# Deepening the software pipeline by one step: products, move, top-MLP and tail schedule shifted, variance-sum and scale reordered on Vector and Scalar

A Trainium2 kernel in raw Bass, reviewed for correctness before it was run.

## The reference

~~~python
import numpy as np
import jax
import jax.numpy as jnp
def _softmax(x, axis=-1):
    return jax.nn.softmax(x, axis=axis)
def _gelu(x):
    return jax.nn.gelu(x, approximate=True)
def _silu(x):
    return jax.nn.silu(x)
def _sigmoid(x):
    return jax.nn.sigmoid(x)
def _layernorm(x, axis=-1, eps=1e-05):
    m = jnp.mean(x, axis=axis, keepdims=True)
    v = jnp.var(x, axis=axis, keepdims=True)
    return (x - m) / jnp.sqrt(v + eps)
def _scatter_add(tgt, idx, src, axis=0):
    return tgt.at[idx].add(src)
def _segment_sum(src, seg, n):
    return jax.ops.segment_sum(src, seg, n)
kernel_name = 'mk_dlrm_tower_d1_rec_r8_f7c4b3'
def setup_inputs(seed: int=0):
    np.random.seed(seed)
    _w = jnp.asarray
    def _rec_inputs():
        import jax
        import jax.numpy as jnp
        _tk = jax.random.key(seed)
        ids = jnp.stack([jax.random.randint(jax.random.fold_in(_tk, 200 + f), (2048,), 0, v, jnp.int32) for f, v in enumerate([12500, 1250, 125000, 12500, 1000, 12500, 1000, 12500, 125000, 1000, 1000, 1000, 1000, 125000, 12500, 1250, 1000, 1250, 1250, 12500, 12500, 1000, 12500, 1000, 1250, 1250])], axis=1)
        tbl_0 = 0.05 * jax.random.normal(jax.random.fold_in(_tk, 500 + 0), (12500, 64), jnp.float32)
        tbl_1 = 0.05 * jax.random.normal(jax.random.fold_in(_tk, 500 + 1), (1250, 64), jnp.float32)
        tbl_2 = 0.05 * jax.random.normal(jax.random.fold_in(_tk, 500 + 2), (125000, 64), jnp.float32)
        tbl_3 = 0.05 * jax.random.normal(jax.random.fold_in(_tk, 500 + 3), (12500, 64), jnp.float32)
        tbl_4 = 0.05 * jax.random.normal(jax.random.fold_in(_tk, 500 + 4), (1000, 64), jnp.float32)
        tbl_5 = 0.05 * jax.random.normal(jax.random.fold_in(_tk, 500 + 5), (12500, 64), jnp.float32)
        tbl_6 = 0.05 * jax.random.normal(jax.random.fold_in(_tk, 500 + 6), (1000, 64), jnp.float32)
        tbl_7 = 0.05 * jax.random.normal(jax.random.fold_in(_tk, 500 + 7), (12500, 64), jnp.float32)
        tbl_8 = 0.05 * jax.random.normal(jax.random.fold_in(_tk, 500 + 8), (125000, 64), jnp.float32)
        tbl_9 = 0.05 * jax.random.normal(jax.random.fold_in(_tk, 500 + 9), (1000, 64), jnp.float32)
        tbl_10 = 0.05 * jax.random.normal(jax.random.fold_in(_tk, 500 + 10), (1000, 64), jnp.float32)
        tbl_11 = 0.05 * jax.random.normal(jax.random.fold_in(_tk, 500 + 11), (1000, 64), jnp.float32)
        tbl_12 = 0.05 * jax.random.normal(jax.random.fold_in(_tk, 500 + 12), (1000, 64), jnp.float32)
        tbl_13 = 0.05 * jax.random.normal(jax.random.fold_in(_tk, 500 + 13), (125000, 64), jnp.float32)
        tbl_14 = 0.05 * jax.random.normal(jax.random.fold_in(_tk, 500 + 14), (12500, 64), jnp.float32)
        tbl_15 = 0.05 * jax.random.normal(jax.random.fold_in(_tk, 500 + 15), (1250, 64), jnp.float32)
        tbl_16 = 0.05 * jax.random.normal(jax.random.fold_in(_tk, 500 + 16), (1000, 64), jnp.float32)
        tbl_17 = 0.05 * jax.random.normal(jax.random.fold_in(_tk, 500 + 17), (1250, 64), jnp.float32)
        tbl_18 = 0.05 * jax.random.normal(jax.random.fold_in(_tk, 500 + 18), (1250, 64), jnp.float32)
        tbl_19 = 0.05 * jax.random.normal(jax.random.fold_in(_tk, 500 + 19), (12500, 64), jnp.float32)
        tbl_20 = 0.05 * jax.random.normal(jax.random.fold_in(_tk, 500 + 20), (12500, 64), jnp.float32)
        tbl_21 = 0.05 * jax.random.normal(jax.random.fold_in(_tk, 500 + 21), (1000, 64), jnp.float32)
        tbl_22 = 0.05 * jax.random.normal(jax.random.fold_in(_tk, 500 + 22), (12500, 64), jnp.float32)
        tbl_23 = 0.05 * jax.random.normal(jax.random.fold_in(_tk, 500 + 23), (1000, 64), jnp.float32)
        tbl_24 = 0.05 * jax.random.normal(jax.random.fold_in(_tk, 500 + 24), (1250, 64), jnp.float32)
        tbl_25 = 0.05 * jax.random.normal(jax.random.fold_in(_tk, 500 + 25), (1250, 64), jnp.float32)
        _rk = jax.random.fold_in(_tk, 7)
        r_dense_t = 7.22013e-05 + 1.00017 * jax.random.normal(jax.random.fold_in(_rk, 101), (2048, 256), jnp.float32)
        W_top1 = 0.0360844 * jax.random.normal(jax.random.fold_in(_tk, 801), (768, 512), jnp.float32)
        W_top2 = 0.0441942 * jax.random.normal(jax.random.fold_in(_tk, 802), (512, 256), jnp.float32)
        W_top3 = 0.0625 * jax.random.normal(jax.random.fold_in(_tk, 803), (256, 1), jnp.float32)
        b_top1 = jnp.zeros((512,), jnp.float32)
        b_top2 = jnp.zeros((256,), jnp.float32)
        return (r_dense_t, ids, tbl_0, tbl_1, tbl_2, tbl_3, tbl_4, tbl_5, tbl_6, tbl_7, tbl_8, tbl_9, tbl_10, tbl_11, tbl_12, tbl_13, tbl_14, tbl_15, tbl_16, tbl_17, tbl_18, tbl_19, tbl_20, tbl_21, tbl_22, tbl_23, tbl_24, tbl_25, W_top1, b_top1, W_top2, b_top2, W_top3)
    r_dense_t, ids, tbl_0, tbl_1, tbl_2, tbl_3, tbl_4, tbl_5, tbl_6, tbl_7, tbl_8, tbl_9, tbl_10, tbl_11, tbl_12, tbl_13, tbl_14, tbl_15, tbl_16, tbl_17, tbl_18, tbl_19, tbl_20, tbl_21, tbl_22, tbl_23, tbl_24, tbl_25, W_top1, b_top1, W_top2, b_top2, W_top3 = _rec_inputs()
    def _L0_rec_setup():
        import jax, jax.numpy as jnp
        import numpy as np
        EPS = 1e-05
        NI = 33
        TRIL_I, TRIL_J = np.tril_indices(NI, k=-1)
        def layer_norm(x, g, b):
            m = jnp.mean(x, axis=-1, keepdims=True)
            v = jnp.mean(jnp.square(x - m), axis=-1, keepdims=True)
            return (x - m) * jax.lax.rsqrt(v + EPS) * g + b
        key = jax.random.key(seed)
        ks = jax.random.split(key, 8)
        B, D_DENSE, N_SP, D_SP = (4096, 256, 26, 64)
        E, PROJ, MAXD, NFLAT = (128, 32, 512, 528)
        dense_t = jax.random.normal(ks[0], (B, D_DENSE), dtype=jnp.float32)
        sparse_t = jax.random.normal(ks[1], (B, N_SP, D_SP), dtype=jnp.float32)
        Wd = jax.random.normal(ks[2], (E, D_DENSE), dtype=jnp.float32) / np.sqrt(D_DENSE)
        Ws = jax.random.normal(ks[3], (E, D_SP), dtype=jnp.float32) / np.sqrt(D_SP)
        Wsi = jax.random.normal(ks[4], (PROJ, N_SP), dtype=jnp.float32) / np.sqrt(N_SP)
        Wl = jax.random.normal(ks[5], (MAXD, NFLAT), dtype=jnp.float32) / np.sqrt(NFLAT)
        gd = jnp.ones((E,), jnp.float32)
        bd = jnp.zeros((E,), jnp.float32)
        gs = jnp.ones((E,), jnp.float32)
        bs = jnp.zeros((E,), jnp.float32)
        gsi = jnp.ones((PROJ,), jnp.float32)
        bsi = jnp.zeros((PROJ,), jnp.float32)
        gl = jnp.ones((MAXD,), jnp.float32)
        bl = jnp.zeros((MAXD,), jnp.float32)
        return {'dense_t': dense_t, 'sparse_t': sparse_t, 'Wd': Wd, 'gd': gd, 'bd': bd, 'Ws': Ws, 'gs': gs, 'bs': bs, 'Wsi': Wsi, 'gsi': gsi, 'bsi': bsi, 'Wl': Wl, 'gl': gl, 'bl': bl, 'dims_in_use': 384}
    _L0_rec_all = _L0_rec_setup()
    _L0_rec_in = {k: v for k, v in _L0_rec_all.items() if k in ('Wd', 'gd', 'bd', 'Ws', 'gs', 'bs', 'Wsi', 'gsi', 'bsi', 'Wl', 'gl', 'bl')}
    del _L0_rec_all
    return {'r_dense_t': r_dense_t, 'ids': ids, 'tbl_0': tbl_0, 'tbl_1': tbl_1, 'tbl_2': tbl_2, 'tbl_3': tbl_3, 'tbl_4': tbl_4, 'tbl_5': tbl_5, 'tbl_6': tbl_6, 'tbl_7': tbl_7, 'tbl_8': tbl_8, 'tbl_9': tbl_9, 'tbl_10': tbl_10, 'tbl_11': tbl_11, 'tbl_12': tbl_12, 'tbl_13': tbl_13, 'tbl_14': tbl_14, 'tbl_15': tbl_15, 'tbl_16': tbl_16, 'tbl_17': tbl_17, 'tbl_18': tbl_18, 'tbl_19': tbl_19, 'tbl_20': tbl_20, 'tbl_21': tbl_21, 'tbl_22': tbl_22, 'tbl_23': tbl_23, 'tbl_24': tbl_24, 'tbl_25': tbl_25, 'W_top1': W_top1, 'b_top1': b_top1, 'W_top2': W_top2, 'b_top2': b_top2, 'W_top3': W_top3, 'L0_rec_Wd': _L0_rec_in['Wd'], 'L0_rec_gd': _L0_rec_in['gd'], 'L0_rec_bd': _L0_rec_in['bd'], 'L0_rec_Ws': _L0_rec_in['Ws'], 'L0_rec_gs': _L0_rec_in['gs'], 'L0_rec_bs': _L0_rec_in['bs'], 'L0_rec_Wsi': _L0_rec_in['Wsi'], 'L0_rec_gsi': _L0_rec_in['gsi'], 'L0_rec_bsi': _L0_rec_in['bsi'], 'L0_rec_Wl': _L0_rec_in['Wl'], 'L0_rec_gl': _L0_rec_in['gl'], 'L0_rec_bl': _L0_rec_in['bl']}
def reference(r_dense_t, ids, tbl_0, tbl_1, tbl_2, tbl_3, tbl_4, tbl_5, tbl_6, tbl_7, tbl_8, tbl_9, tbl_10, tbl_11, tbl_12, tbl_13, tbl_14, tbl_15, tbl_16, tbl_17, tbl_18, tbl_19, tbl_20, tbl_21, tbl_22, tbl_23, tbl_24, tbl_25, W_top1, b_top1, W_top2, b_top2, W_top3, L0_rec_Wd, L0_rec_gd, L0_rec_bd, L0_rec_Ws, L0_rec_gs, L0_rec_bs, L0_rec_Wsi, L0_rec_gsi, L0_rec_bsi, L0_rec_Wl, L0_rec_gl, L0_rec_bl):
    import jax
    import jax.numpy as jnp
    def _L0_rec_ref(dense_t, sparse_t, Wd, gd, bd, Ws, gs, bs, Wsi, gsi, bsi, Wl, gl, bl, dims_in_use):
        import jax, jax.numpy as jnp
        import numpy as np
        EPS = 1e-05
        NI = 33
        TRIL_I, TRIL_J = np.tril_indices(NI, k=-1)
        def layer_norm(x, g, b):
            m = jnp.mean(x, axis=-1, keepdims=True)
            v = jnp.mean(jnp.square(x - m), axis=-1, keepdims=True)
            return (x - m) * jax.lax.rsqrt(v + EPS) * g + b
        x = layer_norm(dense_t @ Wd.T, gd, bd)
        y = layer_norm(jnp.einsum('bnd,ed->bne', sparse_t, Ws), gs, bs)
        y = jnp.einsum('bne,pn->bep', y, Wsi)
        y = layer_norm(y, gsi, bsi)
        y = jnp.swapaxes(y, 1, 2)
        T = jnp.concatenate([x[:, None, :], y], axis=1)
        Z = jnp.einsum('bnd,bmd->bnm', T, T)
        Zflat = Z[:, TRIL_I, TRIL_J]
        out = layer_norm(Zflat @ Wl.T, gl, bl)
        maxd = out.shape[-1]
        mask = (jnp.arange(maxd) < dims_in_use).astype(out.dtype)
        return out * mask
    e = jnp.stack([tbl_0[ids[:, 0]], tbl_1[ids[:, 1]], tbl_2[ids[:, 2]], tbl_3[ids[:, 3]], tbl_4[ids[:, 4]], tbl_5[ids[:, 5]], tbl_6[ids[:, 6]], tbl_7[ids[:, 7]], tbl_8[ids[:, 8]], tbl_9[ids[:, 9]], tbl_10[ids[:, 10]], tbl_11[ids[:, 11]], tbl_12[ids[:, 12]], tbl_13[ids[:, 13]], tbl_14[ids[:, 14]], tbl_15[ids[:, 15]], tbl_16[ids[:, 16]], tbl_17[ids[:, 17]], tbl_18[ids[:, 18]], tbl_19[ids[:, 19]], tbl_20[ids[:, 20]], tbl_21[ids[:, 21]], tbl_22[ids[:, 22]], tbl_23[ids[:, 23]], tbl_24[ids[:, 24]], tbl_25[ids[:, 25]]], axis=1)
    z = _L0_rec_ref(r_dense_t, e, L0_rec_Wd, L0_rec_gd, L0_rec_bd, L0_rec_Ws, L0_rec_gs, L0_rec_bs, L0_rec_Wsi, L0_rec_gsi, L0_rec_bsi, L0_rec_Wl, L0_rec_gl, L0_rec_bl, 384)
    z = z.reshape(z.shape[0], -1)
    h = jnp.concatenate([z, r_dense_t], axis=1)
    h = jnp.maximum(h @ W_top1 + b_top1, 0.0)
    h = jnp.maximum(h @ W_top2 + b_top2, 0.0)
    y = h @ W_top3
    return y
_drawn_inputs = setup_inputs
def setup_inputs(seed=0):
    import zlib
    import numpy as np
    out = dict(_drawn_inputs(seed))
    spreads = {'b_top1': (0.0, 0.1),
     'b_top2': (0.0, 0.1),
     'L0_rec_gd': (1.0, 0.6),
     'L0_rec_bd': (0.0, 0.8),
     'L0_rec_gs': (1.0, 0.6),
     'L0_rec_bs': (0.0, 0.1),
     'L0_rec_gsi': (1.0, 0.2),
     'L0_rec_bsi': (0.0, 0.1),
     'L0_rec_gl': (1.0, 0.2),
     'L0_rec_bl': (0.0, 0.1)}
    factors = {}
    for name, (base, spread) in spreads.items():
        noise = np.random.default_rng([zlib.crc32(name.encode()), seed]).standard_normal(out[name].shape)
        drawn = base * np.exp(spread * noise) if base else spread * noise
        out[name] = jnp.asarray(drawn.astype(out[name].dtype))
    for name, factor in factors.items():
        out[name] = (out[name] * factor).astype(out[name].dtype)
    return out
~~~

## The kernel before

This version passed the check below.

Parts that the change does not touch are left out, as marked.

~~~python
from contextlib import ExitStack
import numpy as np
import concourse.bass as bass
from concourse import mybir
F32 = mybir.dt.float32
I32 = mybir.dt.int32
ALU = mybir.AluOpType
ACT = mybir.ActivationFunctionType
AX = mybir.AxisListType
P = 128
B = 2048
NS = 26
D = 64
E = 128
PR = 32
MAXD = 512
KEEP = 384
DD = 256
H1, H2 = 512, 256
EPS = 1e-5
UNIT = 128
NU = B // UNIT
BLK = 64
TILES = BLK * NS // P
COLS = 2 * D
SUP = 256
NSUP = B // SUP
GRP = 16
ZC = PR + 2
C0 = 2
CZ = C0 + ZC
SLOTS = 6
SPAN = ((0, 11, 2, 2), (11, 23, 4, 2), (23, 32, 6, 0))
BASE = (0, 22, 70)
QS = 8
KT1 = (KEEP + DD) // P
EB = 3
DB = 4
GROUPS = ((0, 4), (4, 7), (7, 10), (10, 13))
PIECES = ((0, 2), (2, 4), (4, 6))
HALVES = ((0, 2), (2, 4)), ((4, 6), (6, 7)), ((7, 9), (9, 10)), ((10, 12), (12, 13))
WIDE = 2
TILE = PR * WIDE
ROUNDS = ((0, 4), (4, 8))
NR = len(ROUNDS)
def first_sample(t):
    return P * t // NS
def mix_pieces(h):
    out = []
    for t in range(GRP * NS * h // P, (GRP * NS * (h + 1) - 1) // P + 1):
        lo = max(GRP * h, first_sample(t))
        hi = min(GRP * (h + 1) - 1, (P * t + P - 1) // NS)
        out.append((t, lo, hi - lo + 1))
    return out
TURN_AT, GRAM_AT, SCALE_AT, MIX_AT, PROJ_AT, CHAIN_AT, PROD_AT, ZOUT_AT = 1, 1, 1, 2, 2, 2, 3, 3
XCOL_AT, SUMCOL_AT, MOVE_AT, FLAT_AT, TURNZ_AT, GAINZ_AT = 2, 3, 6, 8, 11, 12
TOP1_AT, TOP2_AT, TOP3_AT = (17, 18, 19), 23, 24
LAST = NSUP - 1
TAIL = 8 * LAST + 7
LAST1_AT, LAST2_AT, LAST3_AT = (TAIL + 6, TAIL + 7), (TAIL + 7, TAIL + 8), (TAIL + 8, TAIL + 9)
RELU1_AT, RELU2_AT = (TAIL + 7, TAIL + 8), (TAIL + 8, TAIL + 9)
STEPS = TAIL + 11
def chunk(s, lag):
    c = s - lag
    return (c // 4, c % 4) if 0 <= c < 4 * NU else None
def unit(s, lag):
    c = s - lag
    return c // 4 if c >= 0 and c % 4 == 0 and c // 4 < NU else None
def sup(s, lag):
    c = s - lag
    return c // 8 if c >= 0 and c % 8 == 0 and c // 8 < NSUP else None
def x_of(s, part):
    if s == part:
        return 0
    i = sup(s, part - 4)
    return i if i else None
def top1_of(s, part):
    if s == TAIL + (3, 3, 4)[part]:
        return LAST - 1
    j = sup(s, TOP1_AT[part])
    return j if j is not None and j < LAST - 1 else None
def top2_of(s):
    if s == TAIL + 5:
        return LAST - 1
    j = sup(s, TOP2_AT)
    return j if j is not None and j < LAST - 1 else None
def top3_of(s):
    if s == TAIL + 6:
        return LAST - 1
    j = sup(s, TOP3_AT)
    return j if j is not None and j < LAST - 1 else None
def col_of(s, lag):
    if s == lag:
        return 0
    u = unit(s, lag - 1)
    return u if u else None
def flat_of(s):
    if s > TAIL:
        return {TAIL + 1: (NU - 2, (0,)), TAIL + 2: (NU - 2, (1, 2)), TAIL + 5: (NU - 1, (0, 1, 2))}.get(s)
    for piece in range(3):
        u = unit(s, FLAT_AT + piece)
        if u is not None:
            return u, (piece,)
    return None
def turn_z_of(s):
    if s > TAIL:
        return {TAIL + 3: NU - 2, TAIL + 6: NU - 1}.get(s)
    return unit(s, TURNZ_AT)
def gains_z_of(s):
    if s > TAIL + 1:
        return {TAIL + 5: NU - 2, TAIL + 7: NU - 1}.get(s)
    return unit(s, GAINZ_AT)
def half_of(s, steps):
    return steps.index(s) if s in steps else None
def dlrm(nc, x_in, out):
    with ExitStack() as ctx:
        def sb(name, shape, dt=F32):
            return ctx.enter_context(nc.sbuf_tensor(name, shape, dt))
        def ps(name):
            return ctx.enter_context(nc.psum_tensor(name, [P, 512], F32))
        def sem(name):
            return ctx.enter_context(nc.semaphore(name))
        ids = sb("ids", [P, NU * 2 * TILES], I32)
        row0 = sb("row0", [P, 2 * TILES], I32)
        eye = sb("eye", [P, P])
        ones = sb("ones", [P, P])
        epsc = sb("epsc", [P, 1])
        wt2 = sb("wt2", [P, E])
        gsb = sb("gsb", [P, E])
        wc2 = sb("wc2", [P, P])
        gram_w = sb("gram_w", [P, P])
        proj = sb("proj", [P, E])
        mixrows = sb("mixrows", [P, TILES, PR])
        mixmask = sb("mixmask", [P, TILES, 6])
        mix_w = sb("mix_w", [P, TILES, 6, PR])
        cvec = sb("cvec", [P, PR])
        biasc = sb("biasc", [P, PR])
        small = sb("small", [P, 24])
        vecs = sb("vecs", [P, 21])
        gscol, gdcol, bdcol, gpcol, bpcol = (vecs[:, c:c + 1] for c in range(5))
        bscol, growcol = vecs[:, 5:6], vecs[:, 20:21]
        glc, blc = vecs[:, 6:9], vecs[:, 9:12]
        b1c, b2c, w3c = vecs[:, 12:16], vecs[:, 16:18], vecs[:, 18:20]
        gq = sb("gq", [P, SLOTS])
        bq = sb("bq", [P, QS])
        wdt = sb("wdt", [P, 2, E])
        wz = sb("wz", [P, SLOTS, MAXD])
        w1 = sb("w1", [P, KT1, H1])
        w2 = sb("w2", [P, 4, H2])
        sel = sb("sel", [P, 4, P])
        emb = sb("emb", [P, EB, TILES, COLS])
        embt = sb("embt", [P, 2, 512])
# ... lines 153 to 169 left out
        zn = sb("zn", [P, KEEP])
        part = sb("part", [P, MAXD])
        hst = sb("hst", [P, 6])
        hmv = sb("hmv", [P, 2])
# ... lines 174 to 195 left out
        turned, embt_ok, grammed, prod_ok = sem("turned"), sem("embt_ok"), sem("grammed"), sem("prod_ok")
        var_ok, vclip_ok, std_ok, rstd_ok, scaled = (
            sem("var_ok"), sem("vclip_ok"), sem("std_ok"), sem("rstd_ok"), sem("scaled"))
        mixed, u_ok, projected = sem("mixed"), sem("u_ok"), sem("projected")
        y_ok, sq_ok, ssum_ok, sstd_ok, srs_ok, t_ok = (
            sem("y_ok"), sem("sq_ok"), sem("ssum_ok"), sem("sstd_ok"), sem("srs_ok"), sem("t_ok"))
        xcol_ok, z_done, zc_ok, sumcol_ok = sem("xcol_ok"), sem("z_done"), sem("zc_ok"), sem("sumcol_ok")
        zs_in, zr_ok = [sem("zs_in0"), sem("zs_in1")], sem("zr_ok")
        flat_done, hst_ok, hmv_ok, hstd_ok, hrs_ok, zn_ok = (
            sem("flat_done"), sem("hst_ok"), sem("hmv_ok"), sem("hstd_ok"), sem("hrs_ok"), sem("zn_ok"))
        znt_done, zt_ok = sem("znt_done"), sem("zt_ok")
        top1_done, h1_ok = sem("top1_done"), sem("h1_ok")
        last_done = sem("last_done")
        top2_done, h2_ok, top3_done, y_out = sem("top2_done"), sem("h2_ok"), sem("top3_done"), sem("y_out")
        x_done, xst_ok, xmv_ok, xstd_ok, xrs_ok, xn_ok, xt_done, xs_ok, sx_done, sx_ok = (
            sem("x_done"), sem("xst_ok"), sem("xmv_ok"), sem("xstd_ok"), sem("xrs_ok"), sem("xn_ok"),
            sem("xt_done"), sem("xs_ok"), sem("sx_done"), sem("sx_ok"))
        stored = sem("stored")
        N_SMALL = 9
        N_LATE = 6
        def after(eng, s, value):
            if value > 0:
                eng.wait_ge(s, value)
        def rows_from(b, j, part):
            v0, v1, rows, col = SPAN[part]
            low = TILE * (j // WIDE) + j % WIDE + WIDE * v0
            return zbig[low:low + WIDE * (v1 - v0 - 1) + 1:WIDE, b, j % WIDE, col:col + SLOTS * rows, :]
        def rows_to(j, part):
            v0, v1, rows, col = SPAN[part]
            return zs[BASE[part]:BASE[part] + (v1 - v0) * rows, j]
        block = ctx.enter_context(nc.Block())
        @block.gpsimd
        def _(pool):
            pool.wait_ge(ids_ok, 1)
            for u in range(NU):
                e = u % EB
                for c in range(4):
                    after(pool, mixed, 4 * (u - EB) + min(c + 2, 4))
                    after(pool, turned, 4 * u + c - 1)
                    for part, (t0, t1) in enumerate(HALVES[c]):
                        if part == 1:
                            after(pool, z_done, NR * (4 * u + c - 4) + 1)
                        for t in range(t0, t1):
                            for a in range(2):
                                col = 2 * TILES * u + 2 * t + a
                                pool.indirect_dma_start(
                                    emb[:, e, t, D * a:D * a + D], None, x_in["tables"],
                                    bass.IndirectOffsetOnAxis(ap=ids[:, col:col + 1], axis=0),
                                ).then_inc(emb_in[e][c], 16)
        @block.sync
        def _(sp):
            def load_dense(i):
                after(sp, top1_done, 2 * (i - DB) + 2)
                sp.dma_start(dense[:, i % DB, :, :], x_in["dense"][:, :, SUP * i:SUP * i + SUP]
                             ).then_inc(dense_in[i % DB], 16)
            sp.dma_start(ids[:, :], x_in["ids"]).then_inc(ld_ids, 16)
            sp.dma_start(row0[:, :], x_in["row0"]).then_inc(ld_ids, 16)
            sp.dma_start(wt2[0:D, :], x_in["wst"]).then_inc(ld_small, 16)
            sp.dma_start(wt2[D:P, :], x_in["wst"]).then_inc(ld_small, 16)
            sp.dma_start(eye[:, :], x_in["eye"]).then_inc(ld_small, 16)
            sp.dma_start(gsb[:, :], x_in["gs"].partition_broadcast(P)).then_inc(ld_small, 16)
            sp.dma_start(vecs[:, :], x_in["vecs"]).then_inc(ld_small, 16)
            sp.dma_start(wdt[:, :, :], x_in["wdt"]).then_inc(ld_small, 16)
            sp.dma_start(mixrows[:, :, :], x_in["mixrows"]).then_inc(ld_small, 16)
            sp.dma_start(mixmask[:, :, :], x_in["mixmask"]).then_inc(ld_small, 16)
            sp.dma_start(wsib, x_in["wsi"].partition_broadcast(P)).then_inc(ld_small, 16)
            load_dense(0)
            sp.dma_start(wfull[:, :, :], x_in["wfull"]).then_inc(ld_late, 16)
            sp.dma_start(bq[:, :], x_in["bq"]).then_inc(ld_late, 16)
            sp.dma_start(wz[:, :, :], x_in["wrows"]).then_inc(ld_late, 16)
            sp.dma_start(gq[:, :], x_in["gq"]).then_inc(ld_late, 16)
            sp.dma_start(wx, x_in["wx"]).then_inc(ld_late, 16)
            sp.dma_start(sel[:, :, :], x_in["sel"]).then_inc(ld_late, 16)
            for i in range(1, DB):
                load_dense(i)
            sp.dma_start(w1[:, :, :], x_in["w1"]).then_inc(ld_mlp, 16)
            sp.dma_start(w2[:, :, :], x_in["w2"]).then_inc(ld_mlp, 16)
            def move_products(u):
                sp.wait_ge(zc_ok, 4 * NR * (u + 1))
                sp.wait_ge(sumcol_ok, u + 1)
                after(sp, zr_ok, u)
                for j in range(4 if u < NU - 1 else 2):
                    for part in range(3):
                        sp.dma_start(rows_to(j, part), rows_from(u % 2, j, part)).then_inc(zs_in[u % 2], 16)
            for s in range(STEPS):
                u = unit(s, MOVE_AT)
                if u is not None:
                    move_products(u)
                i = sup(s, TOP2_AT)
                if i is not None and i + DB < NSUP:
                    load_dense(i + DB)
            sp.wait_ge(stored, 16 * NSUP)
        @block.tensor
        def _(pe):
            pe.wait_ge(pre_v, 3)
            pe.transpose(bank_t[:, 0:P], wt2[:, :], eye[:, :]).then_inc(pre_p, 1)
            pe.wait_ge(pre_a, 1)
            pe.matmul(bank_u[:, 0:D], wc2[:, :], wc2[:, 0:D], start=True, stop=True).then_inc(pre_p, 1)
            pe.wait_ge(pre_a, 3)
            def turn(u, k):
                e, (t0, t1) = u % EB, GROUPS[k]
                pe.wait_ge(emb_in[e][k], 16 * 2 * (t1 - t0) * (u // EB + 1))
                after(pe, embt_ok, 4 * u + k)
                after(pe, zc_ok, NR * (4 * u + k - 2))
                for t in range(t0, t1):
                    mm = pe.transpose(bank_t[:, P * (t - t0):P * (t - t0) + P], emb[:, e, t, :], eye[:, :])
                mm.then_inc(turned, 1)
            def gram(u, k):
                t0, t1 = GROUPS[k]
                pe.wait_ge(embt_ok, 4 * u + k + 1)
                after(pe, scaled, 4 * u + k)
                for t in range(t0, t1):
                    o = P * (t - t0)
                    mm = pe.matmul(bank_g[:, o:o + P], embt[:, k % 2, o:o + P], gram_w[:, :],
                                   start=True, stop=True)
                mm.then_inc(grammed, 1)
            def mix(u, h):
                e = u % EB
                pieces = mix_pieces(h)
                if u == 0 and h == 0:
                    pe.wait_ge(pre_v, 9)
                pe.wait_ge(scaled, 4 * u + h + 1)
                after(pe, u_ok, 4 * u + h)
                for c, (t, lo, cnt) in enumerate(pieces):
                    o = PR * (lo - GRP * h)
                    w0 = PR * (lo - first_sample(t))
                    mm = pe.matmul(
                        bank_u[:, o:o + PR * cnt], emb[:, e, t, :],
                        mix_w[:, t, :, :].rearrange("p s v -> p (s v)")[:, w0:w0 + PR * cnt],
                        start=(c == 0), stop=(c == len(pieces) - 1), skip_group_check=True)
                mm.then_inc(mixed, 1)
            def project(u, h):
                pe.wait_ge(u_ok, 4 * u + h + 1)
                after(pe, y_ok, 2 * (4 * u + h))
                for a in range(2):
                    q = slice(D * a, D * a + D)
                    mm = pe.matmul(bank_y[a][:, :], proj[q, :], us[q, h % 2, :], start=True, stop=True)
                mm.then_inc(projected, 1)
            def products(u, h, i):
                if i == 0:
                    pe.wait_ge(t_ok, 4 * u + h + 1)
                    pe.wait_ge(xcol_ok, u + 1)
                after(pe, zc_ok, NR * (4 * u + h))
                o_bank = (bank_z, bank_t)[i]
                g0, g1 = ROUNDS[i]
                for g in range(g0, g1):
                    for q in range(4 // WIDE):
                        o = ZC * WIDE * (g - g0)
                        some = tt[:, u % 2, 4 // WIDE * (8 * h + g) + q, :, :].rearrange("p c w -> p (c w)")
                        mm = pe.matmul(o_bank[TILE * q:TILE * q + TILE, o:o + ZC * WIDE],
                                       some[:, C0 * WIDE:ZC * WIDE], some, start=True, stop=True)
                mm.then_inc(z_done, 1)
            def flat(u, piece):
                s0, s1 = PIECES[piece]
# ... lines 350 to 380 left out
            def open_last():
                pe.wait_ge(y_ok, 8 * NU)
                pe.wait_ge(zc_ok, 4 * NR * NU)
                for c in range(4):
                    for t in (3, 4):
                        pe.matmul(last_banks[c][:, 0:UNIT], w1[:, t, P * c:P * c + P],
                                  dense[:, LAST % DB, t - 3, UNIT:2 * UNIT], start=(t == 3), stop=False)
            def last1(a):
                cols = slice(UNIT * a, UNIT * a + UNIT)
                pe.wait_ge(zt_ok, NU - 1 + a)
                if a == 0:
                    pe.wait_ge(scaled, 4 * NU)
                for c in range(4):
                    if a == 0:
# ... lines 395 to 404 left out
            def last2(a):
# ... lines 406 to 410 left out
                else:
                    pe.wait_ge(zt_ok, NU)
                for c in range(2):
                    for t in range(4):
# ... lines 415 to 417 left out
            def last3(a):
                cols = slice(UNIT * a, UNIT * a + UNIT)
                pe.wait_ge(h2_ok, LAST + 1 + a)
                pe.wait_ge(t_ok, 4 * NU)
                pe.wait_ge(zc_ok, 4 * NR * NU)
                for c in range(2):
                    mm = pe.matmul(bank_z[0:1, cols], w3c[:, c:c + 1], h2[:, c, cols],
# ... lines 425 to 459 left out
            def late(s):
                if s == 4:
                    pe.wait_ge(late_v, 2)
                    pe.matmul(bank_h[:, :], sel[:, 0, :], part[:, :], start=True, stop=True).then_inc(late_p, 1)
                if s == 5:
                    pe.wait_ge(late_v, 4)
                    pe.matmul(bank_h[:, :], sel[:, 1, :], part[:, :], start=True, stop=True).then_inc(late_p, 1)
                if s == 6:
                    pe.wait_ge(late_v, 5)
                    pe.matmul(bank_h[:, :], sel[:, 2, :], part[:, :], start=True, stop=True).then_inc(late_p, 1)
                if s == 7:
                    pe.wait_ge(late_v, 6)
                    pe.matmul(bank_h[:, :], sel[:, 3, :], wx, start=True, stop=True).then_inc(late_p, 1)
            for s in range(STEPS):
                c = chunk(s, TURN_AT)
                if c:
                    turn(*c)
                c = chunk(s, MIX_AT)
                if c:
                    mix(*c)
                c = chunk(s, GRAM_AT)
                if c:
                    gram(*c)
                c = chunk(s, PROJ_AT)
                if c:
                    project(*c)
                pd = chunk(s, PROD_AT)
                if pd:
                    products(*pd, 0)
                    products(*pd, 1)
                for piece in range(3):
                    j = top1_of(s, piece)
                    if j is not None:
                        top1(j, piece)
                uf = flat_of(s)
                if uf:
                    for piece in uf[1]:
                        flat(uf[0], piece)
                j = top2_of(s)
                if j is not None:
                    top2(j)
                if s == TAIL + 5:
                    open_last()
                i = x_of(s, 0)
                if i is not None:
                    dense_x(i)
                i = x_of(s, 1)
                if i is not None:
                    turn_x(i)
                i = x_of(s, 2)
                if i is not None:
                    sum_x(i)
                u = turn_z_of(s)
                if u is not None:
                    turn_z(u)
                j = top3_of(s)
                if j is not None:
                    top3(j)
                a = half_of(s, LAST1_AT)
                if a is not None:
                    last1(a)
                a = half_of(s, LAST2_AT)
                if a is not None:
                    last2(a)
                a = half_of(s, LAST3_AT)
                if a is not None:
                    last3(a)
                late(s)
        @block.scalar
        def _(act):
            A = nc.scalar.activation
            act.wait_ge(pre_p, 1)
            act.copy(wc2[:, :], bank_t[:, 0:P]).then_inc(pre_a, 1)
            act.wait_ge(pre_p, 2)
            act.wait_ge(ones_ok, 1)
            act.mul(gram_w[0:D, 0:D], bank_u[0:D, 0:D], 1.0 / E).then_inc(pre_a, 1)
            act.mul(gram_w[D:P, D:P], bank_u[D:P, 0:D], 1.0 / E).then_inc(pre_a, 1)
            def rows_out(u, k):
                act.wait_ge(turned, 4 * u + k + 1)
                after(act, grammed, 4 * u + k - 1)
                w = P * (GROUPS[k][1] - GROUPS[k][0])
                act.copy(embt[:, k % 2, 0:w], bank_t[:, 0:w]).then_inc(embt_ok, 1)
            def root_e(u, k):
                act.wait_ge(vclip_ok, 4 * u + k + 1)
                c = slice(2 * GROUPS[k][0], 2 * GROUPS[k][1])
                A(std[:, c], var[:, c], ACT.Sqrt).then_inc(std_ok, 1)
            def mixed_out(u, h):
                act.wait_ge(mixed, 4 * u + h + 1)
                after(act, projected, 4 * u + h - 1)
# ... lines 549 to 561 left out
            def products_out(u, h, i):
                act.wait_ge(z_done, NR * (4 * u + h) + i + 1)
                if h == 0 and i == 0:
                    after(act, zs_in[u % 2], 12 * 16 * (u // 2))
                g0, g1 = ROUNDS[i]
                act.copy(zbig[:, u % 2, :, C0:CZ, 8 * h + g0:8 * h + g1],
                         (bank_z, bank_t)[i][:, 0:ZC * WIDE * (g1 - g0)].rearrange("p (g c w) -> p w c g", c=ZC, w=WIDE)
                         ).then_inc(zc_ok, 1)
            def z_rows(u):
                act.wait_ge(zs_in[u % 2], 12 * 16 * (u // 2 + 1))
# ... lines 572 to 574 left out
            def xcol(u):
                act.wait_ge(xs_ok, u // 2 + 1)
                after(act, z_done, 4 * NR * (u - 1))
                act.copy(tt[:, u % 2, :, 0, :],
                         xs[:, UNIT * (u % 2):UNIT * (u % 2) + UNIT].rearrange("p (q w) -> p q w", w=WIDE)
# ... lines 580 to 630 left out
                    ins = A(h1[:, c, cols], o, ACT.Relu, bias=b1c[:, c:c + 1])
                ins.then_inc(h1_ok, 1)
            def last_relu2(a):
                cols = slice(UNIT * a, UNIT * a + UNIT)
                act.wait_ge(top2_done, LAST + 1 + a)
                act.wait_ge(top3_done, LAST)
                o = bank_h if a else bank_m
                for c in range(2):
                    ins = A(h2[:, c, cols], o[:, UNIT * c:UNIT * c + UNIT], ACT.Relu, bias=b2c[:, c:c + 1])
                ins.then_inc(h2_ok, 1)
            def last_store():
                act.wait_ge(top3_done, LAST + 2)
                act.wait_ge(stored, 16 * LAST)
                act.copy(yrow[:, :], bank_z[0:1, 0:SUP]).then_inc(y_out, 1)
                act.wait_ge(y_out, LAST + 1)
                act.dma_start(out[:, SUP * LAST:SUP * LAST + SUP], yrow[:, :]).then_inc(stored, 16)
            def move_rest():
                act.wait_ge(zc_ok, 4 * NR * NU)
                act.wait_ge(sumcol_ok, NU)
                act.wait_ge(zr_ok, NU - 1)
                for j in range(2, 4):
                    for part in range(3):
                        act.dma_start(rows_to(j, part), rows_from((NU - 1) % 2, j, part)
                                      ).then_inc(zs_in[(NU - 1) % 2], 16)
            def relu2(j):
                act.wait_ge(top2_done, j + 1)
                after(act, top3_done, j)
                for c in range(2):
                    ins = A(h2[:, c, :], bank_m[:, SUP * c:SUP * c + SUP], ACT.Relu,
                            bias=b2c[:, c:c + 1])
                ins.then_inc(h2_ok, 1)
            def store_y(j):
                act.wait_ge(top3_done, j + 1)
                after(act, stored, 16 * j)
                act.copy(yrow[:, :], bank_m[0:1, 0:SUP]).then_inc(y_out, 1)
                act.wait_ge(y_out, j + 1)
                act.dma_start(out[:, SUP * j:SUP * j + SUP], yrow[:, :]).then_inc(stored, 16)
            for s in range(STEPS):
                c = chunk(s, GRAM_AT)
                if c:
                    rows_out(*c)
                c = chunk(s - 1, CHAIN_AT)
                if c:
                    root_s(*c)
                c = chunk(s, PROJ_AT)
                if c:
                    mixed_out(*c)
                u = unit(s - 2, MOVE_AT)
                if u is not None:
                    z_rows(u)
                u = gains_z_of(s)
                if u is not None and u != NU - 2:
                    gains_z(u)
                j = top1_of(s, 2)
                if j is not None:
                    relu1(j, 0)
                j = top1_of(s - 1, 2)
                if j is not None:
                    relu1(j, 1)
                j = top2_of(s - 1)
                if j is not None:
                    relu2(j)
                j = top3_of(s - 1)
                if j is not None:
                    store_y(j)
                a = half_of(s, RELU1_AT)
                if a is not None:
                    last_relu1(a)
                a = half_of(s, RELU2_AT)
                if a is not None:
                    last_relu2(a)
                if s == TAIL + 10:
                    last_store()
                i = x_of(s - 1, 1)
                if i is not None:
                    gains_x(i)
                i = x_of(s - 1, 2)
                if i is not None:
                    sum_x_out(i)
                u = turn_z_of(s)
                if u is not None:
                    root_h(u)
                i = x_of(s, 1)
                if i is not None:
                    root_x(i)
                pj, se, pd = chunk(s, CHAIN_AT), chunk(s, SCALE_AT), chunk(s, ZOUT_AT)
                if se:
                    root_e(*se)
                if pd:
                    products_out(*pd, 0)
                    products_out(*pd, 1)
                if pj:
                    squares(*pj, 0)
                    squares(*pj, 1)
                if pd == (NU - 1, 3):
                    move_rest()
                u = col_of(s, XCOL_AT)
                if u is not None:
                    xcol(u)
                u = col_of(s, SUMCOL_AT)
                if u is not None:
                    place_sum_x(u)
                if gains_z_of(s) == NU - 2:
                    gains_z(NU - 2)
        @block.vector
        def _(dve):
            TT = dve.tensor_tensor
            dve.memset(epsc[:, :], EPS)
            dve.memset(ones[:, :], 1.0)
            dve.memset(gram_w[:, :], 0.0)
            dve.memset(zs[:, :, :, :], 0.0)
            dve.memset(zbig[:, :, :, 1, :], 1.0)
            dve.memset(tt[:, :, :, 1, :], 1.0).then_inc(ones_ok, 1)
            dve.wait_ge(ld_ids, 32)
            drawn = ids[:, :].rearrange("p (u c) -> p u c", c=2 * TILES)
            TT(drawn, drawn,
               row0[:, :].unsqueeze(1).broadcast_to([P, NU, 2 * TILES]), ALU.add).then_inc(ids_ok, 1)
            dve.wait_ge(ld_small, 16 * N_SMALL)
            dve.wait_ge(ones_ok, 1)
# ... lines 750 to 774 left out
            def late(s):
                if s == 3:
                    dve.wait_ge(ld_late, 16 * N_LATE)
                    dve.tensor_scalar(part[:, :], wfull[:, 0, :], bq[:, 0:1], None, ALU.mult).then_inc(part_ok, 1)
                    for q in range(1, QS):
                        dve.wait_ge(part_ok, q)
                        dve.scalar_tensor_tensor(out=part[:, :], in0=wfull[:, q, :], scalar=bq[:, q:q + 1],
                                                 in1=part[:, :], op0=ALU.mult, op1=ALU.add).then_inc(part_ok, 1)
                    dve.wait_ge(part_ok, QS)
                    dve.tensor_scalar(small[:, 18:19], bpcol, E / 2.0, None, ALU.mult).then_inc(late_v, 1)
# ... lines 785 to 820 left out
            def add_bias(u, h):
                dve.wait_ge(projected, 4 * u + h + 1)
                if h == 0:
                    after(dve, z_done, 4 * NR * (u - 1))
                if u == 0 and h == 0:
                    dve.wait_ge(pre_v, 10)
                n = GRP // WIDE
                for a in range(2):
                    q0 = n * (2 * h + a)
                    TT(tt[:, u % 2, q0:q0 + n, C0:ZC, :],
                       bank_y[a][:, :].rearrange("p (q w v) -> p q v w", w=WIDE, v=PR),
                       biasc[:, :].unsqueeze(1).unsqueeze(3).broadcast_to([P, n, PR, WIDE]), ALU.add
                       ).then_inc(y_ok, 1)
            def sum_s(u, h):
                dve.wait_ge(sq_ok, 2 * (4 * u + h) + 2)
                dve.tensor_reduce(ssum[:, h % 2, :], sq[:, :, :], AX.X, ALU.add).then_inc(ssum_ok, 1)
            def scale_t(u, h):
                dve.wait_ge(sstd_ok, 4 * u + h + 1)
                after(dve, zc_ok, NR * (4 * u + h))
                srs = bank_z[:, 512 - 2 * GRP:512]
                dve.reciprocal(srs, sstd[:, h % 2, :]).then_inc(srs_ok, 1)
                dve.wait_ge(srs_ok, 4 * u + h + 1)
                n = 2 * GRP // WIDE
                y = tt[:, u % 2, n * h:n * h + n, C0:ZC, :]
                TT(y, y, srs.rearrange("p (q w) -> p q w", w=WIDE).unsqueeze(2).broadcast_to([P, n, PR, WIDE]),
                   ALU.mult).then_inc(t_ok, 1)
            def stats_x(i):
                dve.wait_ge(x_done, i + 1)
                for a in range(2):
                    ins = dve.bn_stats(xst[:, a, :], bank_m[:, E * a:E * a + E])
                ins.then_inc(xst_ok, 1)
                dve.wait_ge(xst_ok, i + 1)
                for a in range(2):
                    ins = dve.bn_aggr(xmv[:, a, :], xst[:, a, :])
                ins.then_inc(xmv_ok, 1)
            def norm_x(i):
                dve.wait_ge(xstd_ok, i + 1)
                dve.reciprocal(xrs[:, :], xstd[:, :]).then_inc(xrs_ok, 1)
                dve.wait_ge(xrs_ok, i + 1)
                after(dve, xt_done, i)
                for a in range(2):
                    dve.tensor_scalar(xb[:, a, :], bank_m[:, E * a:E * a + E], xmv[:, a, 0:1], xrs[:, a:a + 1],
                                      ALU.subtract, ALU.mult).then_inc(xn_ok, 1)
            def stats_h(u):
                dve.wait_ge(flat_done, u + 1)
                dve.bn_stats(hst[:, :], bank_h[:, :]).then_inc(hst_ok, 1)
                dve.wait_ge(hst_ok, u + 1)
                dve.bn_aggr(hmv[:, :], hst[:, :]).then_inc(hmv_ok, 1)
            def norm_h(u):
                dve.wait_ge(hstd_ok, u + 1)
                dve.reciprocal(hrs[:, :], hstd[:, :]).then_inc(hrs_ok, 1)
                dve.wait_ge(hrs_ok, u + 1)
                after(dve, znt_done, u)
                dve.tensor_scalar(zn[:, :], bank_h[:, 0:KEEP], hmv[:, 0:1], hrs[:, :],
                                  ALU.subtract, ALU.mult).then_inc(zn_ok, 1)
            for s in range(STEPS):
                c = chunk(s - 1, CHAIN_AT)
                if c:
                    scale_t(*c)
                late(s)
                u = turn_z_of(s)
                if u is not None:
                    stats_h(u)
                i = x_of(s, 1)
                if i is not None:
                    stats_x(i)
                pj, se = chunk(s, CHAIN_AT), chunk(s, SCALE_AT)
                if se:
                    times_e(*se)
                    reduce_e(*se)
                if u is not None:
                    norm_h(u)
                if i is not None:
                    norm_x(i)
                if pj:
                    add_bias(*pj)
                if se:
                    scale_e(*se)
                if pj:
                    sum_s(*pj)
def order():
    g, j = np.divmod(np.arange(UNIT), 4)
    return (UNIT * np.arange(NU)[:, None] + 32 * j + g).reshape(-1)
def kernel(**inputs):
    import concourse.bacc as bacc
    from concourse.bass_utils import run_bass_kernel_spmd
    g = {k: np.asarray(v) for k, v in inputs.items()}
    tables = [g[f"tbl_{f}"] for f in range(NS)]
    at = order()
    by_unit = g["ids"][at].reshape(NU, 4, 2, GRP, NS).transpose(0, 2, 1, 3, 4)
    row = np.arange(BLK * NS).reshape(TILES, P).T
    starts = np.concatenate([[0], np.cumsum([t.shape[0] for t in tables])[:-1]]).astype(np.int32)
    first = np.array([first_sample(t) for t in range(TILES)])
    p, q = np.meshgrid(np.arange(PR), np.arange(PR), indexing="ij")
    hi, lo = np.maximum(p, q) + 1, np.minimum(p, q) + 1
    wl = np.concatenate([g["L0_rec_Wl"], np.zeros((MAXD, 1), np.float32)], axis=1).T
    pair = np.where(p == q, wl.shape[0] - 1, hi * (hi - 1) // 2 + lo)
    wfull = wl[pair].reshape(PR, 4, QS, MAXD).transpose(1, 0, 2, 3).reshape(P, QS, MAXD)
    vec = np.concatenate([np.repeat(np.arange(v0, v1), rows) for v0, v1, rows, _ in SPAN])
    run = np.concatenate([np.tile(np.arange(rows), v1 - v0) for v0, v1, rows, _ in SPAN])
    col0 = np.concatenate([np.full((v1 - v0) * rows, c) for v0, v1, rows, c in SPAN])
    spare = P - len(vec)
    vec, run, col0 = (np.concatenate([a, np.full(spare, x)])[:, None] for a, x in ((vec, 0), (run, 0), (col0, 99)))
    col = col0 + SLOTS * run + np.arange(SLOTS)[None, :]
    other = np.clip(col - 4, 0, PR - 1)
    mixed = (col >= 4) & (col - 4 < vec)
    none = wl.shape[0] - 1
    of_x = np.arange(PR) * (np.arange(PR) + 1) // 2
    wrows = wl[np.where(mixed, pair[vec, other], np.where(col == 2, of_x[vec], none))]
    gq = np.where(mixed, g["L0_rec_gsi"][other], np.float32(1.0))
    wx = np.zeros((P, MAXD), np.float32)
    wx[0:PR] = wl[of_x]
    sel = np.zeros((P, 4, P), np.float32)
    for v in range(PR):
        part = [v0 <= v < v1 for v0, v1, _, _ in SPAN].index(True)
        sel[v::PR, 0 if part == 2 else 1, BASE[part] + (v - SPAN[part][0]) * SPAN[part][2]] = 1.0
        sel[v::PR, 2, BASE[2]] = 1.0
        sel[v, 3, BASE[2]] = 1.0
    dense_t = g["r_dense_t"].T
    w1 = g["W_top1"]
    w1 = np.concatenate([w1[0:KEEP], w1[MAXD:MAXD + DD]], axis=0)
# ... lines 942 to 945 left out
    def four(v):
        return np.tile(v, 4)[:, None]
# ... lines 948 to 954 left out
    arrays = {
        "tables": np.concatenate(tables, axis=0),
        "ids": by_unit.reshape(NU, 2, TILES, P).transpose(3, 0, 2, 1).reshape(P, NU * 2 * TILES),
        "row0": np.repeat(starts[row % NS], 2, axis=1),
        "eye": np.eye(P, dtype=np.float32),
# ... lines 960 to 979 left out
    for name, a in arrays.items():
        a = np.ascontiguousarray(a)
        feed[f"in_{name}"] = a
        aps[name] = nc.dram_tensor(f"in_{name}", a.shape, mybir.dt.from_np(a.dtype), kind="ExternalInput").ap()
    out = nc.dram_tensor("out_y", (1, B), F32, kind="ExternalOutput").ap()
# ... lines 985 to 988 left out
~~~

## The change

The change gives the second layer norm one more pipeline step. `sum_s` moves to the start of the step after `squares`, and `scale_t` and the products move one step later, so that Vector no longer stalls on the Scalar square root between them. Everything after the products (move, flat, transposes of z, the top MLP, the tail) is shifted by one step to follow. The waits that protect `bank_t` and pace the gathers are re-based by one chunk, and Scalar runs `mixed_out` before `root_s` so that projection starts earlier.

~~~diff
--- before.py
+++ after.py
@@ -51,16 +51,16 @@
         lo = max(GRP * h, first_sample(t))
         hi = min(GRP * (h + 1) - 1, (P * t + P - 1) // NS)
         out.append((t, lo, hi - lo + 1))
     return out
-TURN_AT, GRAM_AT, SCALE_AT, MIX_AT, PROJ_AT, CHAIN_AT, PROD_AT, ZOUT_AT = 1, 1, 1, 2, 2, 2, 3, 3
-XCOL_AT, SUMCOL_AT, MOVE_AT, FLAT_AT, TURNZ_AT, GAINZ_AT = 2, 3, 6, 8, 11, 12
-TOP1_AT, TOP2_AT, TOP3_AT = (17, 18, 19), 23, 24
+TURN_AT, GRAM_AT, SCALE_AT, MIX_AT, PROJ_AT, CHAIN_AT, PROD_AT, ZOUT_AT = 1, 1, 1, 2, 2, 2, 4, 4
+XCOL_AT, SUMCOL_AT, MOVE_AT, FLAT_AT, TURNZ_AT, GAINZ_AT = 2, 3, 7, 9, 12, 13
+TOP1_AT, TOP2_AT, TOP3_AT = (18, 19, 20), 24, 25
 LAST = NSUP - 1
 TAIL = 8 * LAST + 7
-LAST1_AT, LAST2_AT, LAST3_AT = (TAIL + 6, TAIL + 7), (TAIL + 7, TAIL + 8), (TAIL + 8, TAIL + 9)
-RELU1_AT, RELU2_AT = (TAIL + 7, TAIL + 8), (TAIL + 8, TAIL + 9)
-STEPS = TAIL + 11
+LAST1_AT, LAST2_AT, LAST3_AT = (TAIL + 7, TAIL + 8), (TAIL + 8, TAIL + 9), (TAIL + 9, TAIL + 10)
+RELU1_AT, RELU2_AT = (TAIL + 8, TAIL + 9), (TAIL + 9, TAIL + 10)
+STEPS = TAIL + 12
 def chunk(s, lag):
     c = s - lag
     return (c // 4, c % 4) if 0 <= c < 4 * NU else None
 def unit(s, lag):
@@ -74,19 +74,19 @@
         return 0
     i = sup(s, part - 4)
     return i if i else None
 def top1_of(s, part):
-    if s == TAIL + (3, 3, 4)[part]:
+    if s == TAIL + (4, 4, 5)[part]:
         return LAST - 1
     j = sup(s, TOP1_AT[part])
     return j if j is not None and j < LAST - 1 else None
 def top2_of(s):
-    if s == TAIL + 5:
+    if s == TAIL + 6:
         return LAST - 1
     j = sup(s, TOP2_AT)
     return j if j is not None and j < LAST - 1 else None
 def top3_of(s):
-    if s == TAIL + 6:
+    if s == TAIL + 7:
         return LAST - 1
     j = sup(s, TOP3_AT)
     return j if j is not None and j < LAST - 1 else None
 def col_of(s, lag):
@@ -95,21 +95,21 @@
     u = unit(s, lag - 1)
     return u if u else None
 def flat_of(s):
     if s > TAIL:
-        return {TAIL + 1: (NU - 2, (0,)), TAIL + 2: (NU - 2, (1, 2)), TAIL + 5: (NU - 1, (0, 1, 2))}.get(s)
+        return {TAIL + 2: (NU - 2, (0,)), TAIL + 3: (NU - 2, (1, 2)), TAIL + 6: (NU - 1, (0, 1, 2))}.get(s)
     for piece in range(3):
         u = unit(s, FLAT_AT + piece)
         if u is not None:
             return u, (piece,)
     return None
 def turn_z_of(s):
-    if s > TAIL:
-        return {TAIL + 3: NU - 2, TAIL + 6: NU - 1}.get(s)
+    if s > TAIL + 1:
+        return {TAIL + 4: NU - 2, TAIL + 7: NU - 1}.get(s)
     return unit(s, TURNZ_AT)
 def gains_z_of(s):
-    if s > TAIL + 1:
-        return {TAIL + 5: NU - 2, TAIL + 7: NU - 1}.get(s)
+    if s > TAIL + 2:
+        return {TAIL + 6: NU - 2, TAIL + 8: NU - 1}.get(s)
     return unit(s, GAINZ_AT)
 def half_of(s, steps):
     return steps.index(s) if s in steps else None
 def dlrm(nc, x_in, out):
@@ -233,9 +233,9 @@
                     after(pool, mixed, 4 * (u - EB) + min(c + 2, 4))
                     after(pool, turned, 4 * u + c - 1)
                     for part, (t0, t1) in enumerate(HALVES[c]):
                         if part == 1:
-                            after(pool, z_done, NR * (4 * u + c - 4) + 1)
+                            after(pool, z_done, NR * (4 * u + c - 5) + 1)
                         for t in range(t0, t1):
                             for a in range(2):
                                 col = 2 * TILES * u + 2 * t + a
                                 pool.indirect_dma_start(
@@ -295,9 +295,9 @@
             def turn(u, k):
                 e, (t0, t1) = u % EB, GROUPS[k]
                 pe.wait_ge(emb_in[e][k], 16 * 2 * (t1 - t0) * (u // EB + 1))
                 after(pe, embt_ok, 4 * u + k)
-                after(pe, zc_ok, NR * (4 * u + k - 2))
+                after(pe, zc_ok, NR * (4 * u + k - 3))
                 for t in range(t0, t1):
                     mm = pe.transpose(bank_t[:, P * (t - t0):P * (t - t0) + P], emb[:, e, t, :], eye[:, :])
                 mm.then_inc(turned, 1)
             def gram(u, k):
@@ -497,9 +497,9 @@
                         flat(uf[0], piece)
                 j = top2_of(s)
                 if j is not None:
                     top2(j)
-                if s == TAIL + 5:
+                if s == TAIL + 6:
                     open_last()
                 i = x_of(s, 0)
                 if i is not None:
                     dense_x(i)
@@ -668,14 +668,14 @@
             for s in range(STEPS):
                 c = chunk(s, GRAM_AT)
                 if c:
                     rows_out(*c)
+                c = chunk(s, PROJ_AT)
+                if c:
+                    mixed_out(*c)
                 c = chunk(s - 1, CHAIN_AT)
                 if c:
                     root_s(*c)
-                c = chunk(s, PROJ_AT)
-                if c:
-                    mixed_out(*c)
                 u = unit(s - 2, MOVE_AT)
                 if u is not None:
                     z_rows(u)
                 u = gains_z_of(s)
@@ -698,9 +698,9 @@
                     last_relu1(a)
                 a = half_of(s, RELU2_AT)
                 if a is not None:
                     last_relu2(a)
-                if s == TAIL + 10:
+                if s == TAIL + 11:
                     last_store()
                 i = x_of(s - 1, 1)
                 if i is not None:
                     gains_x(i)
@@ -873,11 +873,14 @@
                 after(dve, znt_done, u)
                 dve.tensor_scalar(zn[:, :], bank_h[:, 0:KEEP], hmv[:, 0:1], hrs[:, :],
                                   ALU.subtract, ALU.mult).then_inc(zn_ok, 1)
             for s in range(STEPS):
+                c = chunk(s - 2, CHAIN_AT)
+                if c:
+                    scale_t(*c)
                 c = chunk(s - 1, CHAIN_AT)
                 if c:
-                    scale_t(*c)
+                    sum_s(*c)
                 late(s)
                 u = turn_z_of(s)
                 if u is not None:
                     stats_h(u)
@@ -895,10 +898,8 @@
                 if pj:
                     add_bias(*pj)
                 if se:
                     scale_e(*se)
-                if pj:
-                    sum_s(*pj)
 def order():
     g, j = np.divmod(np.arange(UNIT), 4)
     return (UNIT * np.arange(NU)[:, None] + 32 * j + g).reshape(-1)
 def kernel(**inputs):
~~~

## The check

The check is the build for the chip, then a run in the instruction-level simulator with its race detector on. The run must end, and the outputs must be finite and agree with the reference within bounds. The ways it can end:

A. it passes
B. a data race: two accesses to the same memory (SBUF, PSUM or DRAM) that nothing orders, a PSUM bank conflict among them
C. a semaphore race: a wait that different increments can meet, or an increment or clear that is not ordered with a wait and can change what the wait sees
D. deadlock or hang: instructions wait on each other for ever, whether the build finds the cycle, the simulator stops, or the run times out
E. NaN or inf turns up in an output or on the way
F. wrong values: finite, but they differ from the reference by more than the check allows
G. a read of memory that was never written or still holds another tile's data, or an access out of bounds
H. the build refuses the kernel: no space, an operand or instruction that the hardware rules do not allow, or a check of the builder such as low-precision accumulation
I. the chip stops the program with an error

## The review, before the run

Write c for a chunk and s for a step. Step s now runs as follows:
- PE: turn(s-1), mix(s-2), gram(s-1), project(s-2), products(s-4), then the top, x and z work.
- ACT: rows_out(s-1), mixed_out(s-2), root_s(s-3), the top and x work, root_e(s-1), products_out(s-4), squares(s-2).
- DVE: scale_t(s-4), sum_s(s-3), times_e and reduce_e(s-1), add_bias(s-2), scale_e(s-1).

**Checked and found safe**
- `sq`: root_s(c), which needs sum_s(c), precedes squares(c+1) on ACT. The single buffer is ordered.
- `ssum`, `sstd`: scale_t(c-1) waits on `sstd_ok` and precedes sum_s(c) on DVE, so two slots still suffice.
- `srs` in `bank_z`: scale_t(c) waits `zc_ok` >= 2c, and products(c) waits `t_ok` >= c+1. Products use columns 0–271 and `srs` uses 480–511.
- `bank_t`: turn(c) now follows products(c-4) on PE, which needs `zc_ok` >= 2(c-3). That is the new wait. products(c) comes after gram(c+3), which waited for rows_out(c+3).
- `tt`: products of unit u-2 end at step 4u-1, before add_bias and xcol of unit u.
- `zbig`: z_rows(u-2) at step 4u+1 waits for all twelve moves, before place_sum_x(u) at 4u+2 and products_out(u,0) at 4u+4.
- Gathers: chunk k waits for products(k-5), which run at PE step k-1, two steps before turn(k).
- Tail: TAIL = 63. Flat of unit 13 ends at 63, its turn_z is at 64 and its gains_z at 65. The dictionaries take over without loss or duplicate. `STEPS` covers last_store at 74.

**Least trusted: `bank_m`, shared by the top MLP and the dense x path**

`x_of` did not move. dense_x(i) stays at step 8i-4, turn_x at 8i-3 and sum_x at 8i-2.

stats_x and norm_x read `bank_m`, and so do relu2 and store_y. Eight PSUM tensors exist: t, u, g, y0, y1, z, h, m. The first five are in use every step, `bank_z` has only 208 spare columns, and `bank_h` holds flat during top1. So top1, with 4 × 256 columns in two rounds, must also use `bank_m`; its body is not shown.

The old timetable fits this. Top1 ran at 17, 18, 19, x at 20–22, and top2 waited until 23.

In the old version, dense_x(3) ran at PE step 20, after top1(0,2) at step 19. relu1(0,1) ran at ACT step 20 through `top1_of(s - 1, 2)`. A PE wait on `h1_ok` >= 2 was satisfied within the same step.

In the new version, `TOP1_AT = (18, 19, 20)` puts top1(0,2) at PE step 20, ahead of dense_x(3) in that step's code. relu1(0,0) is at ACT step 20, but relu1(0,1) is at ACT step 21.

ACT step 21 opens with rows_out of chunk 20, which does `act.wait_ge(turned, 4 * u + k + 1)`, that is `turned` >= 21. turn(20) is in PE step 21, behind dense_x(3).

The cycle is then: dense_x(3) waits for relu1(0,1), which is queued behind rows_out(20), which waits for turn(20), which is queued behind dense_x(3). No other engine can break it.

The old version needed that wait, because nothing else PE waits for by then follows relu1(0,1). It must order dense_x behind the reader of `bank_m`, since the Trainium skill's PSUM page says that two engines on one bank and quadrant collide. If the wait had been indirect and now fell short, the result would be a race instead.

x(1) at step 4 and x(2) at step 12 precede any top1, so the run would get to step 20 and stop. Numerics and operands are untouched.

Chances: A 14%, B 8%, C 1%, D 73%, E 0.5%, F 2%, G 0.5%, H 0.5%, I 0.5%.

Forecast: D.

## The result

The version deadlocked.

~~~text
DeadlockException: Deadlock detected!
simulate(): machine quiescent with 35 timeline(s) still parked — deadlock:
  core 0 I-1560: parked on SemWait { wait: SyncWait { sync_type: semaphore, id: 148, ant_name: Some("zc_ok"), wait_mode: sem_ge_imm, wait_value: Some(40), wait_reg: None }, receive_overhead_ns: 0 }
  core 0 I-2598: parked on DeviceAcquire { device: Engine { engine: PE, component: WAIT_STAGE }, role: OTHER, parts: DeviceParts { mask: 65535, mode: 0 } }
  core 0 I-2598: parked on SemWait { wait: SyncWait { sync_type: semaphore, id: 162, ant_name: Some("h1_ok"), wait_mode: sem_ge_imm, wait_value: Some(2), wait_reg: None }, receive_overhead_ns: 29 }
  core 0 I-2599: parked on DeviceAcquire { device: Engine { engine: PE, component: WAIT_STAGE }, role: OTHER, parts: DeviceParts { mask: 65535, mode: 0 } }
  core 0 I-2600: parked on DeviceAcquire { device: Engine { engine: PE, component: WAIT_STAGE }, role: OTHER, parts: DeviceParts { mask: 65535, mode: 0 } }
  core 0 I-2601: parked on DeviceAcquire { device: Engine { engine: PE, component: WAIT_STAGE }, role: OTHER, parts: DeviceParts { mask: 65535, mode: 0 } }
  core 0 I-2603: parked on DeviceAcquire { device: Engine { engine: PE, component: WAIT_STAGE }, role: OTHER, parts: DeviceParts { mask: 65535, mode: 0 } }
  core 0 I-2604: parked on DeviceAcquire { device: Engine { engine: PE, component: WAIT_STAGE }, role: OTHER, parts: DeviceParts { mask: 65535, mode: 0 } }
  core 0 I-2605: parked on DeviceAcquire { device: Engine { engine: PE, component: WAIT_STAGE }, role: OTHER, parts: DeviceParts { mask: 65535, mode: 0 } }
  core 0 I-2608: parked on DeviceAcquire { device: Engine { engine: PE, component: WAIT_STAGE }, role: OTHER, parts: DeviceParts { mask: 65535, mode: 0 } }
  core 0 I-535: parked on SemWait { wait: SyncWait { sync_type: semaphore, id: 128, ant_name: Some("turned"), wait_mode: sem_ge_imm, wait_value: Some(21), wait_reg: None }, receive_overhead_ns: 8 }
  core 0 I-5470: parked on SemWait { wait: SyncWait { sync_type: semaphore, id: 128, ant_name: Some("turned"), wait_mode: sem_ge_imm, wait_value: Some(21), wait_reg: None }, receive_overhead_ns: 4 }
  core 0 I-7257: parked on SemWait { wait: SyncWait { sync_type: semaphore, id: 168, ant_name: Some("x_done"), wait_mode: sem_ge_imm, wait_value: Some(4), wait_reg: None }, receive_overhead_ns: 7 }
  core 0 I-7258: parked on DeviceAcquire { device: Engine { engine: DVE, component: WAIT_STAGE }, role: OTHER, parts: DeviceParts { mask: 65535, mode: 0 } }
[cut]
~~~

## The repair

A later version passed the same check. Against the failing version:

~~~diff
--- before.py
+++ after.py
@@ -47,38 +47,38 @@
     return P * t // NS
 def mix_pieces(h):
     out = []
     for t in range(GRP * NS * h // P, (GRP * NS * (h + 1) - 1) // P + 1):
         lo = max(GRP * h, first_sample(t))
         hi = min(GRP * (h + 1) - 1, (P * t + P - 1) // NS)
         out.append((t, lo, hi - lo + 1))
     return out
 TURN_AT, GRAM_AT, SCALE_AT, MIX_AT, PROJ_AT, CHAIN_AT, PROD_AT, ZOUT_AT = 1, 1, 1, 2, 2, 2, 4, 4
-XCOL_AT, SUMCOL_AT, MOVE_AT, FLAT_AT, TURNZ_AT, GAINZ_AT = 2, 3, 7, 9, 12, 13
+XCOL_AT, SUMCOL_AT, MOVE_AT, FLAT_AT, TURNZ_AT, GAINZ_AT = 3, 4, 7, 9, 12, 13
 TOP1_AT, TOP2_AT, TOP3_AT = (18, 19, 20), 24, 25
 LAST = NSUP - 1
 TAIL = 8 * LAST + 7
 LAST1_AT, LAST2_AT, LAST3_AT = (TAIL + 7, TAIL + 8), (TAIL + 8, TAIL + 9), (TAIL + 9, TAIL + 10)
 RELU1_AT, RELU2_AT = (TAIL + 8, TAIL + 9), (TAIL + 9, TAIL + 10)
 STEPS = TAIL + 12
 def chunk(s, lag):
     c = s - lag
     return (c // 4, c % 4) if 0 <= c < 4 * NU else None
 def unit(s, lag):
     c = s - lag
     return c // 4 if c >= 0 and c % 4 == 0 and c // 4 < NU else None
 def sup(s, lag):
     c = s - lag
     return c // 8 if c >= 0 and c % 8 == 0 and c // 8 < NSUP else None
 def x_of(s, part):
     if s == part:
         return 0
-    i = sup(s, part - 4)
+    i = sup(s, part - 3)
     return i if i else None
 def top1_of(s, part):
     if s == TAIL + (4, 4, 5)[part]:
         return LAST - 1
     j = sup(s, TOP1_AT[part])
     return j if j is not None and j < LAST - 1 else None
 def top2_of(s):
     if s == TAIL + 6:
         return LAST - 1
~~~

## Which parts matter

Each of these was run through the same check:

- only the part of the repair at lines 56 to 56 (from `XCOL_AT, SUMCOL_AT, MOVE_AT, FLAT_AT, TURNZ_AT, GAINZ_AT = 2, 3, 7, 9,`) of the failing version: deadlocked, as before
- only the part of the repair at lines 75 to 75 (from `i = sup(s, part - 4)`) of the failing version: passed the check

## Why

**Where the wait stands.** The change moves `TOP1_AT` from `(17, 18, 19)` to `(18, 19, 20)` but leaves `i = sup(s, part - 4)` in `x_of` as it was. For i > 0, `dense_x(i)` therefore stays at step 8i - 4. Top1 of superblock j now ends at step 8j + 20, which is the step of `dense_x(j + 3)`.

The first collision is j = 0, i = 3, at step 20. Within PE's step, `top1(0, 2)` comes first and `dense_x(3)` later.

**The parked PE instruction.** PE is parked on `h1_ok` with `wait_value: Some(2)`. The body of `dense_x` is left out, so the wait has to be located by inference:
- `turned` never reaches 21. PE is therefore at or before `turn(5, 0)`, the first call of its step 21.
- `x_done` stays below 4, because DVE is parked there in `stats_x(3)`. So `dense_x(3)` has not finished.
- Moving only `x_of` cures the run. A wait inside `top1(0, 2)` would not have been moved by that.

The wait thus belongs to `dense_x(3)`.

**The cycle, in code order.**
- ACT issues `relu1(0, 0)` in step 20, through `top1_of(s, 2)`. It issues `relu1(0, 1)` in step 21, through `top1_of(s - 1, 2)`.
- ACT's step 21 begins with `rows_out(5, 0)`, whose `act.wait_ge(turned, 4 * u + k + 1)` asks for 21. `relu1(0, 1)` stands behind it.
- The 21st increment of `turned` comes from `turn(5, 0)`, at the head of PE's step 21 and behind `dense_x(3)` in step 20.
- `dense_x(3)` waits for the second `h1_ok`, which `relu1(0, 1)` gives.

PE waits for ACT and ACT waits for PE, each for something queued behind its own wait.

The other parked waits fit as consequences. `zc_ok` 40 matches `move_products(4)` on the sync engine, since 4 · 2 · 5 = 40. The second `turned` 21 matches the gather loop at u = 5, c = 2, since 4 · 5 + 2 - 1 = 21.

**Why the old version ran.** Top1 of superblock 0 ended at step 19, so `relu1(0, 1)` fell in ACT step 20, behind `rows_out(4, 3)`. That call needs `turned` 20, which `turn(4, 3)` gives at the head of PE's step 20, before `dense_x(3)`.

**The repair.** `i = sup(s, part - 3)` puts `dense_x(3)` at step 21, behind `turn(5, 0)` on PE. ACT can then pass `rows_out(5, 0)` and reach `relu1(0, 1)`. The old distance of one step between the end of top1 and the dense path is restored, and so is that before top2: the x work takes steps 21–23 and `top2(0)` is at 24. This cures the order; no wait is removed. Run alone, this line passed.

The other line, `XCOL_AT` 2 to 3 and `SUMCOL_AT` 3 to 4, deadlocked as before when run alone, so it does not cure the fault. It is not needed after the `x_of` shift either. For i > 0, `gains_x(i)` then runs at ACT step 8i - 1, ahead of `xcol(2i)` at 8i + 1, and `sum_x_out(i)` at 8i, ahead of `place_sum_x(2i)` at 8i + 2.

The other edits of the change (the order of `scale_t`, `sum_s`, `root_s` and `mixed_out`, and the new waits on `zc_ok` and `z_done`) stayed in the passing run and are not at fault.

**Not settled.** The exact wait line in `dense_x`, the body of `relu1` with its `h1_ok` increments, and the PSUM bank that the wait protects are not shown. The tool message gives instruction numbers without names and is cut short.

## On a chip

By the code, a chip would hang too: PE and ACT each wait on a semaphore whose increment stands behind the other's wait, and no other engine supplies it. The Trainium skill's page Debugging Trainium Hangs lists an unsatisfiable set of semaphore waits as a cause of hangs, reported as a timeout; no chip run is shown.

## The review in hindsight

The review forecast D and described this cycle. The deciding step was to notice "`x_of` did not move" while `TOP1_AT` did, and then to place both in numbered steps. It put `dense_x(3)` in PE step 20, `relu1(0,1)` in ACT step 21 behind `rows_out` with `turned` >= 21, and `turn(20)` in PE step 21.

The wait inside `dense_x` was not visible. The review argued that it must exist if top1 and the dense path share a bank: in the old schedule, nothing else PE had waited for by then followed `relu1(0,1)`. The parked `h1_ok` wait for 2, with `x_done` short of 4, bears that out.

Its naming of `bank_m` as the memory shared by top1 and the dense path was an inference from bank capacity, and the runs do not confirm it. The cycle does not depend on which bank it is. It also stated correctly that the failure would come at step 20 and not earlier, because x(1) and x(2) precede any top1.

## What to carry to other kernels

When a hand-written step schedule is deepened, list every stage with its step number, including those whose offsets come from a separate function, and check that each pair tied by a wait keeps its distance. For each wait, find the step and the position in the step where the other engine gives the increment, then read what that engine must pass first. If one of those earlier waits needs an instruction that stands behind the first wait, the kernel deadlocks even though every increment is present in the code.
